# A change to a kernel

A Trainium2 kernel in raw Bass. Each change is traced through the code before it is run; then its result is given, and at the end why.

## The inputs

From the reference program:

~~~python
kernel_name = 'mk_flamingo_gated_d2_seqx_r8_74f243'
~~~

The reference program's inputs, by name, type and shape:

~~~text
x: float32 [32, 128, 128]
ctx_1024: float32 [32, 128, 128]
g_xattn: float32 [2]
g_ffn: float32 [2]
L0_xattn_Wq: float32 [128, 128]
L0_xattn_bq: float32 [128]
L0_xattn_Wk: float32 [128, 128]
L0_xattn_bk: float32 [128]
L0_xattn_Wv: float32 [128, 128]
L0_xattn_bv: float32 [128]
L0_xattn_Wo: float32 [128, 128]
L0_xattn_bo: float32 [128]
L0_ffn_wg1: float32 [128, 32]
L0_ffn_bg1: float32 [32]
L0_ffn_wg2: float32 [32, 40]
L0_ffn_bg2: float32 [40]
L0_ffn_We: float32 [20, 128, 128]
L0_ffn_be: float32 [20, 128]
L1_xattn_Wq: float32 [128, 128]
L1_xattn_bq: float32 [128]
L1_xattn_Wk: float32 [128, 128]
L1_xattn_bk: float32 [128]
L1_xattn_Wv: float32 [128, 128]
L1_xattn_bv: float32 [128]
L1_xattn_Wo: float32 [128, 128]
L1_xattn_bo: float32 [128]
L1_ffn_k0: bool [256, 512]
L1_ffn_k1: bool [512, 512]
L1_ffn_k2: bool [512, 128]
L1_ffn_s0: float32 []
L1_ffn_s1: float32 []
L1_ffn_s2: float32 []
~~~

## The kernel

This version passes the check below. Parts that the changes do not touch are left out, as marked.

~~~python
# ... lines 1 to 4 stand in the diff
F32 = mybir.dt.float32
F16 = mybir.dt.float16
BF16 = mybir.dt.bfloat16
U8 = mybir.dt.uint8
I32 = mybir.dt.int32
ALU = mybir.AluOpType
ACT = mybir.ActivationFunctionType
AX = mybir.AxisListType
SEQS, T, D = 32, 128, 128
GB = 4
GROUPS = SEQS // GB
W = GB * T
H, HD = 16, 8
QUADS, PLACES = 4, 4
# ... lines 19 to 26 left out
NEG = -1e30
EXTRA = 1
NE = 4
NE4 = 8
BUFS = 3
# ... lines 32 to 37 stand in the diff
        self.eng, self.sem, self.n, self.reg, self.stride = eng, sem, 0, None, 0
    def __call__(self, ins):
        self.later(ins)
# ... lines 41 to 44 left out
    def settle(self):
        self.eng.wait_ge(self.sem, self.n if self.reg is None else self.reg * self.stride + self.n)
# ... lines 47 to 51 left out
def build(nc, a, out):
    ctx = ExitStack()
    with ctx:
        def sb(name, shape, dt=F32):
            return ctx.enter_context(nc.sbuf_tensor(name, shape, dt))
# ... lines 57 to 60 left out
        X = sb("X", [T, SEQS + GB * EXTRA, D])
# ... lines 62 to 73 left out
        QS = [sb(f"QS{u}", [D, 4, W], F16) for u in range(2)]
        KS = [sb(f"KS{u}", [D, 4, W], F16) for u in range(2)]
        Qst = [sb(f"Qst{u}", [128, QUADS, W], F16) for u in range(BUFS)]
        Kst = [sb(f"Kst{u}", [128, QUADS, W], F16) for u in range(BUFS)]
        Vpad = [sb(f"Vpad{u}", [T, GB, VH, 32]) for u in range(BUFS)]
        Eq = [sb(f"Eq{k}", [T, QUADS, T]) for k in range(6)]
# ... lines 80 to 91 left out
        GT3 = sb("GT3", [128, GROUPS * W], BF16)
        xs = [Eq[k][:, :, :].rearrange("d i t -> d (i t)") for k in range(4)]
        xs_hi, xs_lo = ([tile[:, part, :] for tile in QS + KS] for part in range(2))
        We_hi = [Qst[0][:, k, :] for k in range(E // SPAN)]
        We_lo = [tile[:, 2, :] for tile in QS + KS]
        yT = sb("yT", [D, W])
        scratch = [XN2T[:, k * W:(k + 1) * W] for k in range(6)]
        zmin, zexp, zmax = ({"q": scratch[2 * k], "k": scratch[2 * k + 1]} for k in range(3))
        den = sb("den", [128, W])
        dens = [den[:, :], On[:, 1, :]]
        E4 = [tile[:, :, :] for tile in Eq] + [Oraw[:, k, :].rearrange("s (i t) -> s i t", i=PLACES) for k in range(2)]
        phiQ = [sb(f"phiQ{u}", [128, W]) for u in range(2)]
# ... lines 104 to 110 stand in the diff
        We = sb("We", [D, E, D])
        beR = sb("beR", [128, D])
        beres = sb("beres", [128, D])
        BE = sb("BE", [128, PARTS, D], BF16)
        bkcut = sb("bkcut", [128, D], BF16)
        BK = sb("BK", [128, D], BF16); ONES = sb("ONES", [128, T], BF16)
        k0 = sb("k0", [D, 2, FF], U8); k1 = sb("k1", [128, FC, FF], U8); k2 = sb("k2", [128, FC, D], U8)
        w0 = sb("w0", [D, FF], F16); w1 = sb("w1", [128, FC, FF], F16); w2 = sb("w2", [128, FC, D], F16)
# ... lines 119 to 125 stand in the diff
        xh, xl = Qst[0][:, 0, :], Qst[0][:, 1, :]
        u0h, u0l, u1h, u1l = (tile[:, :, :] for tile in Kst + Qst[1:2])
        M0, M1, PA0, PA1, PB0, PB1, PO0, PO1 = (bank(n) for n in ("M0", "M1", "PA0", "PA1", "PB0", "PB1", "PO0", "PO1"))
        PA, PB, PO = [PA0, PA1], [PB0, PB1], [PO0, PO1]
# ... lines 130 to 143 stand in the diff
            S[name] = sem(name)
        STACKED = [[sem(f"stacked{u}_quad{q}") for q in range(QUADS)] for u in range(BUFS)]
        PER_QUAD = 16 * 2
        STACKED4 = (GROUPS + 1) // BUFS * PER_QUAD
# ... lines 148 to 150 left out
        LN3 = LN2 + GROUPS
        LN4 = LN3 + GROUPS + EXTRA
        def known(n, least):
            return isinstance(n, int) and n < least
# ... lines 155 to 157 left out
        def uses(n):
            return n // BUFS + 1
# ... lines 160 to 168 left out
        def _(sp):
            xg = a["x"].rearrange("b t d -> t b d")
            sp.dma_start(X[:, 0:2 * GB, :], xg[:, 0:2 * GB, :]).then_inc(S["x_first"], 16)
            sp.dma_start(ctxg[0][:, :], a["ctxT"][:, 0:W]).then_inc(S["ctx0_in0"], 16)
            sp.dma_start(ctxg[1][:, :], a["ctxT"][:, W:2 * W]).then_inc(S["ctx0_in1"], 16)
# ... lines 174 to 179 left out
            sp.dma_start(X[:, 2 * GB:SEQS, :], xg[:, 2 * GB:SEQS, :]).then_inc(S["x_rest"], 16)
            def stack(dst, src, u, q):
                sp.dma_start(dst[u][:, q, :], src[32 * q:32 * q + 32, :, :]).then_inc(STACKED[u][q], 16)
            for n in range(-1, GROUPS + 1):
# ... lines 184 to 201 left out
                if n >= 0 and n + 2 < GROUPS:
                    sp.wait_ge(S["v_ps"], n + 1)
                    sp.dma_start(ctxg[n % 2][:, :], group(a["ctxT"], n + 2, W)).then_inc(S[f"ctx0_in{n % 2}"], 16)
# ... lines 205 to 207 left out
            sp.dma_start(ctxg[0][:, :], a["ctxT"][:, 0:W]).then_inc(S["ctx1_in0"], 16)
            sp.dma_start(ctxg[1][:, :], a["ctxT"][:, W:2 * W]).then_inc(S["ctx1_in1"], 16)
            def next_ctx(n, u):
                sp.wait_ge(S["k3_ps"], n)
                sp.dma_start(ctxg[1 - u][:, :], group(a["ctxT"], n + 1, W)).then_inc(S[f"ctx1_in{1 - u}"], 16)
            def linear_group(n, g, u):
# ... lines 214 to 223 left out
                sp.wait_ge(S["q3_hi"], n + 1)
                sp.wait_ge(S["q3_lo"], n + 1)
# ... lines 226 to 230 left out
            with sp.Fori(0, GROUPS) as n:
                sp.wait_ge(S["out_ready"], n + 1)
                sp.dma_start(og[:, bass.ds(n * GB, GB), :], X[:, bass.ds(n * GB, GB), :]).then_inc(S["out_done"], 16)
            sp.wait_ge(S["out_done"], 16 * GROUPS)
        @block.scalar
        def _(act):
            for dst, src in ((Wq0, "WqT0"), (Wk0, "WkT0"), (Wv0, "WvT0")):
                act.dma_start(dst[:, :], a[src]).then_inc(S["w_attn"], 16)
            for j, src in enumerate(("bq0", "bk0", "bv0")):
                act.dma_start(cols[:, j:j + 1], column(src)).then_inc(S["w_attn"], 16)
# ... lines 241 to 255 stand in the diff
                    act.wait_ge(S["q_ps"], n)
                nc.scalar.copy(xnT[:, :], M0[:, :]).then_inc(S["xnT_ready"], 1)
            def gate_input(n):
                act.wait_ge(S["t2_ps"], n + 1)
                nc.scalar.copy(group(XN2T, n, W), M0[:, :]).then_inc(S["t2_ready"], 1)
            def gate_gelu(n):
# ... lines 262 to 266 left out
                nc.scalar.activation(hT[0:HID, :], M0[0:HID, :], ACT.Gelu, bias=bg1[:, :]).then_inc(S["hid_ready"], 1)
            def gate_exp(n):
                act.wait_ge(S["lmax"], n + 1)
                nc.scalar.activation(PRB[:, :, :].rearrange("t s e -> t (s e)"), LOG[:, :, :].rearrange("t s e -> t (s e)"),
                                     ACT.Exp).then_inc(S["lexp"], 1)
            def weights_scaled(k):
# ... lines 273 to 275 left out
                nc.scalar.activation(span, span, ACT.Copy, scale=SCALE1).then_inc(S["we_scaled"], 1)
            def weights_high(k):
                act.wait_ge(S["we_scaled"], k + 1)
                if k == 0:
                    act.wait_ge(S["pb_ps"], (GROUPS - 1) * 16)
                nc.scalar.copy(We_hi[k].rearrange("d (e n) -> d e n", e=SPLIT), We[:, SPAN * k:SPAN * k + SPLIT, :])\
                  .then_inc(S["we_high"], 1)
            def gates_by_expert(n):
                act.wait_ge(S["gt_ps"], n + 1)
                nc.scalar.copy(group(GT3, n, W), M0[:, :]).then_inc(S["gt_ready"], 1)
            def queries_high(n):
                act.wait_ge(S["q_ps"], n + 1)
                if known(n, 1):
                    act.wait_ge(S["prep_q"], 1)
                else:
                    parts_read((n - 1) % BUFS, uses(n - 1) * PER_QUAD)
                nc.scalar.activation(QS[0][:, 0:3:2, :], M1[:, :].unsqueeze(1).broadcast_to([128, 2, W]),
                                     ACT.Identity, bias=cols[:, 5:6]).then_inc(S["q_hi"], 1)
            def keys_high(n):
                act.wait_ge(S["k_ps"], n + 1)
                nc.scalar.activation(KS[0][:, 0:2, :], M0[:, :].unsqueeze(1).broadcast_to([128, 2, W]),
                                     ACT.Identity, bias=cols[:, 1:2]).then_inc(S["k_hi"], 1)
            def values_by_token(n):
# ... lines 299 to 305 left out
                for i in range(PLACES):
                    at = 32 * i + HD * (i % 3)
# ... lines 308 to 327 left out
            def exponentials(n, pair):
                for c in (2 * pair, 2 * pair + 1):
                    done = n * 16 + c
# ... lines 331 to 385 left out
            def inputs_high(g, e):
                if e % SPAN < SPLIT:
# ... lines 388 to 390 left out
                    nc.scalar.copy(xs_hi[e % SPAN], xs[e % 4]).then_inc(S["xs_high"], 1)
            def mix_group(g, gates, inputs):
# ... lines 393 to 414 left out
                nc.scalar.activation(yT[:, :], PO0[:, :], ACT.Copy, scale=1 / (SCALE1 * SCALE1)).then_inc(S["y3_T"], 1)
# ... lines 416 to 424 left out
            def linear_group(n, g, u):
                def queries_sides():
                    act.wait_ge(S["q3_ps"], n + 1)
                    if n == 0:
                        act.wait_ge(S["prep_rest"], 2)
# ... lines 430 to 456 stand in the diff
                    act.wait_ge(S["k3_phi"], n + 1)
                    if known(n, 2):
# ... lines 459 to 462 left out
                    for i in range(PLACES):
                        at = 40 * i
                        last = nc.scalar.copy(
                            vout[:, :, 0:4 * D].rearrange("t b (q e) -> t b q e", e=D)[:, :, :, at:at + HD],
                            phiK[:, :, :].rearrange("t b (q e) -> t b q e", e=32)[:, :, :, 8 * i:8 * i + HD])
                    last.then_inc(S["k3_ready"], 1)
                def values_high():
                    act.wait_ge(S["v3_ps"], n + 1)
                    parts_read(u, stacked4(n - 2))
                    nc.scalar.activation(KS[u][:, 0:2, :], M0[:, :].unsqueeze(1).broadcast_to([128, 2, W]),
                                         ACT.Identity, bias=cols[:, 4:5]).then_inc(S["v3_hi"], 1)
                for p in range(8):
                    if g is not None:
                        c = 2 * p + 1
                        act.wait_ge(S["p4b_odd"], g * 8 + (p + 1))
                        if not (known(g, 1) and c < NE4):
# ... lines 479 to 505 stand in the diff
                nc.scalar.copy(xh[:, :], M0[:, :]).then_inc(S["x4_hi"], 1)
            def relu_hi(dst, ready, done, n, chunks=range(FC)):
                for f in chunks:
                    act.wait_ge(S[ready], n * FC + (f + 1))
                    nc.scalar.activation(dst[:, f, :], RING[f][:, :], ACT.Relu).then_inc(S[done], 1)
            def mlp_group(n, more):
# ... lines 512 to 515 left out
                if more:
                    ln_norm(n + 2, n + (LN4 + 2), "t4_ps", n + 2)
            x_hi(0)
            ln_norm(1, LN4 + 1, "t4_ps", 1)
# ... lines 520 to 523 left out
            relu_hi(u1h, "l2_ps", "u1_hi", GROUPS - 1)
        @block.gpsimd
        def _(pool):
# ... lines 527 to 540 stand in the diff
                return g_.affine_select(out=e, in_=e, compare_op=ALU.is_ge, fill=0.0, base=0,
                                        pattern=[[0, PLACES], [1, T]], channel_multiplier=-1)
            def power(i):
                pool.wait_ge(S["ln_var"], i + 1)
                if not known(i, 1):
                    pool.wait_ge(S["normed"], i)
                g_.tensor_tensor(rstd[:, :], veps[:, :], halfneg[:, :], ALU.pow).then_inc(S["ln_pow"], 1)
                pool.wait_ge(S["ln_pow"], i * 2 + 1)
                g_.tensor_tensor(moved[:, :], mv[:, :, 0], rstd[:, :], ALU.mult).then_inc(S["ln_pow"], 1)
                pool.wait_ge(S["ln_pow"], i * 2 + 2)
                g_.tensor_tensor(shift[:, :], zeroT[:, :], moved[:, :], ALU.subtract).then_inc(S["ln_rstd"], 1)
            pool.wait_ge(S["eps_const"], 1)
# ... lines 553 to 556 left out
            last.then_inc(S["kq_const"], 1)
# ... lines 558 to 563 left out
            ones.then_inc(S["vpad_clear"], 1)
            def xb_add(bias, g, used, ready):
                if not known(g, 1):
                    pool.wait_ge(S[used], g)
                g_.tensor_tensor(XB[:, :, :], group(X, g), bias[:, :].unsqueeze(1).broadcast_to([T, GB, D]), ALU.add)\
                  .then_inc(S[ready], 1)
            def mixture_constants():
# ... lines 571 to 573 left out
                g_.tensor_tensor(expert_rows[:, :], expert_rows[:, :], idf[:, 64:64 + E], ALU.add).then_inc(S["expert_rows"], 1)
                step(g_.iota(iotaI[:, :], [[-1, E]], base=E, channel_multiplier=0))
                g_.tensor_copy(rank[:, :], iotaI[:, :]).then_inc(S["moe_consts"], 1)
            def weights_low(k):
                if k == 0:
                    for q in range(QUADS):
                        pool.wait_ge(STACKED[(GROUPS - 1) % BUFS][q], uses(GROUPS - 1) * PER_QUAD)
                pool.wait_ge(S["we_high"], k + 1)
                g_.tensor_tensor(We_lo[k].rearrange("d (e n) -> d e n", e=SPLIT), We[:, SPAN * k:SPAN * k + SPLIT, :],
                                 We_hi[k].rearrange("d (e n) -> d e n", e=SPLIT), ALU.subtract).then_inc(S["we_split"], 1)
# ... lines 584 to 607 left out
            for s in range(SLOTS):
                n, p = divmod(s, 8)
                if s >= 8 + LEAD:
                    g, pair = divmod(s - 8 - LEAD, 8)
                    for c in (2 * pair, 2 * pair + 1):
                        pool.wait_ge(S["e_exp"], g * 16 + c + 1)
                        g_.affine_select(out=Eq[c % NE][:, :, :], in_=Eq[c % NE][:, :, :], compare_op=ALU.is_ge, fill=0.0,
                                         base=0, pattern=[[0, QUADS], [1, T]], channel_multiplier=-1)\
# ... lines 616 to 620 left out
                if p == 7 and 2 <= n:
                    if n == 2:
                        pool.wait_ge(S["prep_bo"], 1)
# ... lines 624 to 627 left out
            def mix_group(g, layer_norm=None, at=0):
                for e in range(E):
                    if layer_norm is not None and e == at:
                        power(layer_norm)
                    if e % SPAN < SPLIT:
                        pool.wait_ge(S["xs_high"], g * SPLITS + splits(e))
                        g_.tensor_tensor(xs_lo[e % SPAN], xs[e % 4], xs_hi[e % SPAN], ALU.subtract).then_inc(S["xs_low"], 1)
# ... lines 635 to 638 left out
            mix_group(GROUPS - 1, LN3, 6)
            def linear_group(n, g, u):
                def phi_q():
                    pool.wait_ge(S["q3_exp"], n + 1)
                    pool.wait_ge(S["q3_max"], n + 1)
                    if not known(n, 2):
                        pool.wait_ge(S["p4_den"], n - 1)
# ... lines 646 to 653 stand in the diff
                    if not known(n, 1):
                        pool.wait_ge(S["k3_ready"], n)
                        pool.wait_ge(S["z3_ps"], n)
                    g_.tensor_tensor(phiK[:, :, :].rearrange("t b d -> t (b d)"), zmax["k"], zexp["k"], ALU.add)\
                      .then_inc(S["k3_phi"], 1)
                for p in range(8):
# ... lines 660 to 674 stand in the diff
            attention_schedule(linear_group)
            xb_add(bo1, GROUPS - 1, "x3_ready", "p4_xb")
            with pool.Fori(LN4 + 1, LN4 + GROUPS) as n:
                power(n)
        @block.vector
        def _(dve):
            v = nc.vector
            step = Steps(dve, S["dve_step"])
            def ln_stats(i, at):
                src = group(X, i)
                if not known(at, 1):
                    dve.wait_ge(S["ln_rstd"], at)
                for b in range(GB):
                    last = v.bn_stats(stats[:, b, :], src[:, b, :])
                step(last)
                v.memset(veps[:, :], EPS)
                for b in range(GB):
                    last = v.bn_aggr(mv[:, b, :], stats[:, b, :])
                step(last)
# ... lines 694 to 699 stand in the diff
            s = float(1.0 / np.sqrt(np.float32(HD)))
            v.tensor_scalar_mul(Wq0[:, :], Wq0[:, :], s)
            v.tensor_scalar_mul(cols[:, 5:6], cols[:, 0:1], s).then_inc(S["prep_q"], 1)
            v.tensor_copy(bvrep[:, :], cols[:, 2:3].broadcast_to([D, T])).then_inc(S["bv_rep"], 1)
            def prepare_output():
                v.memset(X[:, SEQS:SEQS + GB, :], 0.0)
                v.memset(beR[:, :], 0.0)
                dve.wait_ge(S["tanh_done"], 1)
                dve.wait_ge(S["w_wo"], W_WO)
                dve.wait_ge(S["bo_ps"], 1)
                v.tensor_scalar_mul(Wo0[:, :], Wo0[:, :], tg[:, 0:1]).then_inc(S["prep_wo"], 1)
                step(v.tensor_tensor(bo0[:, :], bo0[:, :], PO1[:, 0:D], ALU.add))
# ... lines 712 to 718 stand in the diff
                step(v.tensor_scalar_mul(fac[:, 1:2], sg[:, 1:2], 0.25))
                step(v.tensor_tensor(w0[:, :], k0[:, 0, :], k0[:, 1, :], ALU.subtract))
                v.tensor_scalar_mul(w0[:, :], w0[:, :], sg[:, 2:3])
                v.tensor_scalar(w1[:, :, :], k1[:, :, :], fac[:, 1:2], fac[:, 2:3], ALU.mult, ALU.subtract)
                v.tensor_scalar(w2[:, :, :], k2[:, :, :], 2.0, -1.0, ALU.mult, ALU.add)
                step(v.tensor_tensor(sc[:, 0:2], sc[:, 0:2], sg[:, 0:2], ALU.mult))
                step(v.tensor_tensor(fac[:, 0:1], sc[:, 0:1], sc[:, 1:2], ALU.mult))
                step(v.tensor_tensor(fac[:, 0:1], fac[:, 0:1], sc[:, 2:3], ALU.mult))
                step(v.tensor_scalar(fac[:, 0:1], fac[:, 0:1], tg[:, 3:4], 32.0, ALU.mult, ALU.mult))
                step(v.tensor_scalar_mul(beR[:, :], beR[:, :], SCALE1))
                step(v.tensor_copy(BE[:, 0, :], beR[:, :]))
                step(v.tensor_tensor(beres[:, :], beR[:, :], BE[:, 0, :], ALU.subtract))
                step(v.tensor_copy(BE[:, 1, :], beres[:, :]))
# ... lines 732 to 738 stand in the diff
                v.tensor_copy(BK[0:1, :], bkcut[0:1, :])
                step(v.tensor_tensor(bk1[:, :], bk1[:, :], bkcut[:, :], ALU.subtract))
                step(v.tensor_copy(bkcut[:, :], bk1[:, :]))
                v.tensor_copy(BK[32:33, :], bkcut[32:33, :])
                step(v.tensor_tensor(bk1[:, :], bk1[:, :], bkcut[:, :], ALU.subtract))
                v.tensor_copy(BK[64:65, :], bk1[64:65, :]).then_inc(S["prep_rest"], 1)
            def by_token(g):
# ... lines 746 to 748 left out
                heads = lambda ps: ps[:, :].rearrange("t (b q r) -> t b q r", b=GB, q=QUADS)
                first, second = heads(M0), heads(M1)
# ... lines 751 to 755 left out
                v.tensor_tensor(Otok[:, :, :, 3, :], second[:, :, :, 0:HD],
                                rden[:, :, :, 3].unsqueeze(3).broadcast_to([T, GB, QUADS, HD]), ALU.mult).then_inc(S["o_tok"], 1)
# ... lines 758 to 765 left out
            def maxima(n, pair):
# ... lines 767 to 769 left out
                for j in range(2):
                    i = 2 * (pair % 2) + j
                    dve.wait_ge(S["pa_ps"], n * 16 + 2 * pair + j + 1)
                    v.reduce_max(rowmax[:, b, i, :], PA[j][:, :].rearrange("t (q s) -> t q s", q=QUADS), AX.X)\
                     .then_inc(S["pa_free"], 1)
            def maxima_split(n):
                dve.wait_ge(S["pa_free"], 16 * (n + 1))
# ... lines 777 to 911 left out
            def x_lo(n):
                dve.wait_ge(S["x4_hi"], n + 1)
                v.tensor_tensor(xl[:, :], M0[:, :], xh[:, :], ALU.subtract).then_inc(S["x4_lo"], 1)
            def add_y4(g):
                dve.wait_ge(S["p4_xb"], g + 1)
                dve.wait_ge(S["p4_y"], g + 1)
                v.tensor_tensor(group(X, g).rearrange("t b d -> t (b d)"), XB[:, :, :].rearrange("t b d -> t (b d)"),
                                M1[:, :], ALU.add).then_inc(S["x3_ready"], 1)
            def denominators(g, u):
                dve.wait_ge(S["z3_ps"], g + 1)
                v.tensor_tensor(dens[u], phiQ[u][:, :], M0[:, :], ALU.mult).then_inc(S["p4_den"], 1)
            def invert(g, u, lo, hi):
                dve.wait_ge(S["p4_eps"], g + 1)
                step.later(v.reciprocal(dens[u][:, lo * T:hi * T], dens[u][:, lo * T:hi * T]))
            def normalise4(g, u):
# ... lines 927 to 930 left out
                v.tensor_tensor(On[:, 0, :], dens[u], PO[u][:, :], ALU.mult).then_inc(S["p4_o"], 1)
            def linear_group(n, g, u):
                before = g is not None and not known(g, 1)
                def weigh(p):
# ... lines 935 to 938 left out
                    v.tensor_tensor(E4[c % NE4], RING[c % 4][:, :].rearrange("s (i t) -> s i t", i=PLACES),
                                    triT[:, :].unsqueeze(1).broadcast_to([T, PLACES, T]), ALU.mult)\
                     .then_inc(S["p4_aD"], 1)
                def values_low():
# ... lines 943 to 962 stand in the diff
                            ln_stats(0, LN4)
                        if p == 5:
                            ln_stats(1, LN4 + 1)
                        if p >= 6:
                            invert(g, 1 - u, 2 * p - 12, 2 * p - 10)
# ... lines 968 to 970 left out
            def relu_lo(dst, hi, hi_done, done, n, chunks=range(FC)):
                for f in chunks:
                    dve.wait_ge(S[hi_done], n * FC + (f + 1))
                    v.scalar_tensor_tensor(dst[:, f, :], RING[f][:, :], 0.0, hi[:, f, :], ALU.max, ALU.subtract)\
                     .then_inc(S[done], 1)
            relu_lo(u0l, u0h, "u0_hi", "u0_lo", 0)
            add_y4(GROUPS - 1)
            def mlp_out(n):
                dve.wait_ge(S["l3_ps"], n + 1)
                x = group(X, n).rearrange("t b d -> t (b d)")
                v.scalar_tensor_tensor(x, M1[:, :], fac[:, 0:1], x, ALU.mult, ALU.add).then_inc(S["out_ready"], 1)
# ... lines 982 to 997 left out
        def _(pe):
            mm = nc.tensor.matmul
            def transposes(dst, src, done):
                for b in range(GB):
                    last = nc.tensor.transpose(dst[:, b * T:(b + 1) * T], src[:, b, :], idf[:, :])
                last.then_inc(S[done], 1)
            def cols_of(b):
                return slice(b * T, (b + 1) * T)
            pe.wait_ge(S["pool_consts"], 1)
# ... lines 1007 to 1010 left out
            def place_scores(u, p):
                b, first = p // 2, 2 * (p % 2)
                for q in range(QUADS):
                    for j, done in enumerate(("p4b_even", "p4b_odd")):
                        rows = slice(32 * (first + j), 32 * (first + j) + 32)
# ... lines 1016 to 1024 left out
            def gate_transposes(n):
                pe.wait_ge(S["normed"], n + (LN2 + 1))
# ... lines 1027 to 1035 left out
            def gate_hidden(n):
# ... lines 1037 to 1042 left out
                mm(M0[0:HID, :], wg1[:, :], group(XN2T, n, W), start=True, stop=True).then_inc(S["hid_ps"], 1)
            def gate_logits(n):
# ... lines 1045 to 1052 left out
                for b in range(GB):
                    last = mm((M1 if known(n, 1) else PO1)[:, b * E:(b + 1) * E], hT[:, cols_of(b)], wg2[:, :], start=True, stop=True)
                last.then_inc(S["log_ps"], 1)
            def transpose_gates(n):
# ... lines 1057 to 1062 left out
                    pe.wait_ge(S["hid_ready"], n + 2)
                for b in range(GB):
                    last = mm(M0[:, cols_of(b)], G3[:, b, :], idb[:, :], start=True, stop=True)
# ... lines 1066 to 1102 stand in the diff
                    pe.wait_ge(S["v_ready"], n + 1)
                    if known(n, 1):
                        pe.wait_ge(S["prep_bo"], 1)
# ... lines 1106 to 1116 stand in the diff
                if known(n, 1):
                    pe.wait_ge(S["prep_q"], 1)
                elif known(n, 4):
# ... lines 1120 to 1122 left out
                mm(M1[:, :], Wq0[:, :], xnT[:, :], start=True, stop=True).then_inc(S["q_ps"], 1)
            def keys(n):
# ... lines 1125 to 1128 left out
                mm(M0[:, :], Wk0[:, :], ctxg[n % 2][:, :], start=True, stop=True).then_inc(S["k_ps"], 1)
# ... lines 1130 to 1136 left out
            def next_normalised(n):
                pe.wait_ge(S["normed"], n + 1)
# ... lines 1139 to 1178 left out
            def project_out(n):
                pe.wait_ge(S["o_norm"], n + 1)
                if known(n, 1):
                    pe.wait_ge(S["prep_wo"], 1)
# ... lines 1183 to 1185 left out
            pe.wait_ge(S["normed"], 1)
# ... lines 1187 to 1191 left out
            pe.wait_ge(S["bv_rep"], 1)
            mm(PO1[:, 0:D], bvrep[:, :], Wo0[:, :], start=True, stop=True).then_inc(S["bo_ps"], 1)
            for s in range(SLOTS + 1):
# ... lines 1195 to 1216 left out
                    out_by_token(n - 2)
                if p == 7 and 2 <= n:
# ... lines 1219 to 1227 stand in the diff
                if e == 0:
                    pe.wait_ge(S["gt_ready"], g + 1)
                if not (known(g, 1) and e < 4):
                    pe.wait_ge(S["xs_ready"], g * E + (e - 3))
                mm(RING[e % 4][:, :], SELE[:, e, :], group(GT3, g, W), start=True, stop=True).then_inc(S["bc_ps"], 1)
            def mix_group(g, more, inputs):
# ... lines 1234 to 1239 left out
                for e in range(E):
# ... lines 1241 to 1250 left out
                    if not more and e == 14:
                        pe.wait_ge(S["normed"], LN3 + 1)
                        transposes(M0, xn, "t3_ps")
                    k, j = divmod(e, SPAN)
                    if j < SPLIT:
# ... lines 1256 to 1262 left out
                        mm(PO0[:, :], We_hi[k][:, own], xs_lo[j], start=False, stop=False).then_inc(S["xs_used"], 1)
                    else:
                        pe.wait_ge(S["xs_ready"], g * E + (e + 1))
                        mm(PO0[:, :], We[:, e, :], xs[e % 4], start=False, stop=e == E - 1).then_inc(S["xs_used"], 1)
# ... lines 1267 to 1280 left out
            pe.wait_ge(S["pa_free"], GROUPS * 16)
# ... lines 1282 to 1292 left out
            def linear_group(n, g, u):
                ug = 1 - u
                def queries_values():
                    pe.wait_ge(S["t3_ready"], n + 1)
                    if known(n, 1):
                        pe.wait_ge(S["x2_ready"], GROUPS)
# ... lines 1299 to 1304 stand in the diff
                def keys():
                    pe.wait_ge(S["q3_max"], n + 1)
                    pe.wait_ge(S["q3_min"], n + 1)
                    mm(M1[:, :], ONES[:, :], BK[:, :].unsqueeze(1).broadcast_to([128, GB, D]), start=True, stop=False)
                    for b in range(GB):
                        last = mm(M1[:, cols_of(b)], ctxg[u][:, cols_of(b)], Wk1[:, :], start=False, stop=b == GB - 1)
                    last.then_inc(S["k3_ps"], 1)
# ... lines 1312 to 1317 left out
                def next_transposed():
                    pe.wait_ge(S["normed"], n + (LN3 + 1))
                    pe.wait_ge(S["p4_den"], n)
                    transposes(M0, xn, "t3_ps")
                def scores(p):
                    if p == 0:
                        for q in range(QUADS):
                            pe.wait_ge(STACKED[ug][q], stacked4(g))
# ... lines 1326 to 1329 left out
                def weigh_keys(g, ug, pair):
                    for m in (2 * pair, 2 * pair + 1):
                        b, i = m // 4, m % 4
                        pe.wait_ge(S["p4_aP" if m % 2 else "p4_aD"], g * 8 + (pair + 1))
# ... lines 1334 to 1346 left out
                for p in range(8):
# ... lines 1348 to 1352 left out
                    if p == 0 and n is not None:
                        next_transposed()
                    if p == 1 and n is not None:
# ... lines 1356 to 1364 stand in the diff
                        pe.wait_ge(S["p4_den"], GROUPS)
                        transposes(M0, xn, "t4_ps")
                if n is None:
                    for p in range(8 - PAIRS_BEHIND, 8):
                        weigh_keys(g, ug, p)
            def linear_out(g, keys_read):
                pe.wait_ge(S["p4_o"], g + 1)
                pe.wait_ge(S["k3_min"], keys_read)
# ... lines 1373 to 1379 left out
            def mlp_first(n):
                pe.wait_ge(S["x4_lo"], n + 1)
                for f in range(FC):
# ... lines 1383 to 1386 left out
                    mm(RING[f][:, :], w0[:, cols_f], xl[:, :], start=False, stop=True).then_inc(S["l1_ps"], 1)
# ... lines 1388 to 1395 left out
            def mlp_third(n):
                pe.wait_ge(S["u1_lo"], n * FC + FC)
                if known(n, 1):
                    pe.wait_ge(S["x3_ready"], GROUPS)
# ... lines 1400 to 1447 left out
~~~

## The check

Each version is built for the chip and then run in the instruction-level simulator with its race detector on. The run must end, and the outputs must be finite and agree with the reference within bounds. A version can fail by a data race, a semaphore race, a deadlock, NaN or inf, wrong values, a read of memory that it has not written, or a refusal by the build. The simulator fills memory that was never written with NaN and refuses most reads of bytes that still belong to an earlier tile.

## Change 1, to the kernel above

~~~diff
--- before.py
+++ after.py
@@ -1,4 +1,5 @@
 from contextlib import ExitStack
+import math
 import numpy as np
 import concourse.bass as bass
 from concourse import mybir
@@ -32,6 +33,7 @@
 LEAD = 4
 SLOTS = 8 * GROUPS + LEAD + 8
 VH = 16
+ROWS = 32
 SCALE1 = 32.0
 class Steps:
     def __init__(self, eng, sem):
@@ -104,7 +106,7 @@
         phiK = sb("phiK", [T, GB, D])
         Wq0 = sb("Wq0", [D, D]); Wk0 = sb("Wk0", [D, D]); Wv0 = sb("Wv0", [D, D]); Wo0 = sb("Wo0", [D, D])
         Wq1 = sb("Wq1", [D, D]); Wk1 = sb("Wk1", [D, D]); Wv1 = sb("Wv1", [D, D]); Wo1 = sb("Wo1", [D, D])
-        cols = sb("cols", [128, 8])
+        cols = sb("cols", [128, 10])
         bvrep = sb("bvrep", [D, T])
         bo0 = sb("bo0", [T, D]); bo1 = sb("bo1", [T, D]); bk1 = sb("bk1", [T, D])
         wg1 = sb("wg1", [D, HID]); bg1 = sb("bg1", [HID, 1]); wg2 = sb("wg2", [HID + 1, E])
@@ -119,7 +121,9 @@
         gates = sb("gates", [128, 4]); tg = sb("tg", [128, 4])
         sc = sb("sc", [128, 3]); sg = sb("sg", [128, 3]); fac = sb("fac", [128, 3])
         idf = sb("idf", [128, 128]); idb = sb("idb", [128, 128], BF16); idh = sb("idh", [128, 128], F16)
-        maskA = sb("maskA", [T, T], BF16)
+        later_keys = sb("later_keys", [T, ROWS], BF16); later_rows = sb("later_rows", [T, PLACES * (T + ROWS)], BF16)
+        unit = sb("unit", [T, ROWS]); place = sb("place", [T, 1])
+        rampI = sb("rampI", [T, ROWS], I32); ramp = sb("ramp", [T, 2, ROWS])
         triT = sb("triT", [T, T])
         SELE = sb("SELE", [128, E, 128], BF16); expert_rows = sb("expert_rows", [128, E])
         iotaI = sb("iotaI", [T, E], I32); rank = sb("rank", [T, E])
@@ -130,14 +134,14 @@
         RING = [PB0, PB1, PA0, PA1]
         S = {}
         for name in ("x_first x_rest w_attn w_rest w_wo gates_in "
-                     "pool_consts expert_rows vpad_clear kq_const eps_const prep_q prep_wo prep_bo tanh_done bv_rep bo_ps "
+                     "pool_consts mask_consts expert_rows vpad_clear kq_const eps_const prep_q prep_wo prep_bo tanh_done bv_rep bo_ps "
                      "ctx0_in0 ctx0_in1 ctx1_in0 ctx1_in1 ln_var ln_pow ln_rstd normed dve_step pool_step "
                      "xnT_ps xnT_ready q_ps q_hi q_lo k_ps k_hi k_lo v_ps v_ready "
                      "pa_ps pa_free m_split m_ps m_T m_in0 m_in1 m_in2 "
                      "pb_ps e_exp e_masked pv_done o_raw ot_ps o_tok on_ps o_norm y_ps x1_ready xb_ready "
                      "t2_ps t2_ready hid_ps hid_ready log_ps lmax lexp gates_done moe_consts "
                      "gt_ps gt_ready bc_ps xs_ready xs_high xs_low xs_used we_scaled we_high we_split y3_T y3_tps x2_ready prep_rest "
-                     "t3_ps t3_ready q3_ps q3_min q3_exp q3_max q3_phi q3_hi q3_wide q3_lo "
+                     "t3_ps t3_ready q3_ps q3_min q3_exp q3_max q3_phi q3_hi q3_lo "
                      "v3_ps v3_hi v3_lo k3_ps k3_min k3_exp k3_max k3_phi k3_ready z3_ps vclear "
                      "p4b_even p4b_odd p4_aD p4_cp p4_aP p4_pv p4_den p4_eps p4_o p4_y x3_ready p4_xb "
                      "t4_ps x4_hi x4_lo l1_ps u0_hi u0_lo l2_ps u1_hi u1_lo l3_ps out_ready out_done").split():
@@ -241,15 +245,16 @@
             def parts_read(u, count):
                 for q in range(QUADS):
                     act.wait_ge(STACKED[u][q], count)
-            def ln_norm(i, at, read, reads):
+            def ln_norm(i, at, read, reads, lo=0, hi=GB):
                 act.wait_ge(S["ln_rstd"], at + 1)
                 if reads is not None:
                     act.wait_ge(S[read], reads)
                 src = group(X, i)
-                for b in range(GB):
+                for b in range(lo, hi):
                     last = nc.scalar.activation(xn[:, b, :], src[:, b, :], ACT.Identity, bias=shift[:, b:b + 1],
                                                 scale=rstd[:, b:b + 1])
-                last.then_inc(S["normed"], 1)
+                if hi == GB:
+                    last.then_inc(S["normed"], 1)
             def normalised_t(n, count):
                 act.wait_ge(S["xnT_ps"], count)
                 if not known(n, 1):
@@ -430,27 +435,24 @@
                     else:
                         act.wait_ge(S["q3_phi"], n)
                     nc.scalar.activation(zmin["q"], M1[:, :], ACT.Relu, bias=cols[:, 6:7], scale=-1.0).then_inc(S["q3_min"], 1)
-                    nc.scalar.activation(zmax["q"], M1[:, :], ACT.Relu, bias=cols[:, 3:4]).then_inc(S["q3_max"], 1)
+                    nc.scalar.activation(zmax["q"], M1[:, :], ACT.Relu, bias=cols[:, 8:9], scale=SCALE1)\
+                      .then_inc(S["q3_max"], 1)
                 def queries_exp():
                     act.wait_ge(S["q3_min"], n + 1)
-                    if n:
-                        act.wait_ge(S["q3_lo"], n)
-                    nc.scalar.activation(zexp["q"], zmin["q"], ACT.Exp, scale=-1.0).then_inc(S["q3_exp"], 1)
+                    nc.scalar.activation(zexp["q"], zmin["q"], ACT.Exp, bias=cols[:, 9:10], scale=-1.0).then_inc(S["q3_exp"], 1)
                 def q_hi():
                     act.wait_ge(S["q3_phi"], n + 1)
-                    nc.scalar.activation(QS[u][:, 0:3:2, :], phiQ[u][:, :].unsqueeze(1).broadcast_to([128, 2, W]), ACT.Copy,
-                                         scale=SCALE1).then_inc(S["q3_hi"], 1)
-                    nc.scalar.activation(zexp["q"], phiQ[u][:, :], ACT.Copy, scale=SCALE1).then_inc(S["q3_wide"], 1)
-                def keys_sides():
+                    nc.scalar.copy(QS[u][:, 0:3:2, :], phiQ[u][:, :].unsqueeze(1).broadcast_to([128, 2, W]))\
+                      .then_inc(S["q3_hi"], 1)
+                def keys_max():
                     act.wait_ge(S["k3_ps"], n + 1)
                     if n:
                         act.wait_ge(S["k3_phi"], n)
-                    nc.scalar.activation(zmin["k"], M1[:, :], ACT.Relu, scale=-1.0).then_inc(S["k3_min"], 1)
                     nc.scalar.activation(zmax["k"], M1[:, :], ACT.Relu).then_inc(S["k3_max"], 1)
                 def keys_exp():
                     act.wait_ge(S["k3_min"], n + 1)
-                    nc.scalar.activation(zexp["k"], zmin["k"], ACT.Exp, scale=-1.0).then_inc(S["k3_exp"], 1)
-                def denominators_eps():
+                    nc.scalar.activation(zexp["k"], zmin["k"], ACT.Exp).then_inc(S["k3_exp"], 1)
+                def denominators_eps(n, u):
                     act.wait_ge(S["p4_den"], n + 1)
                     nc.scalar.activation(dens[u], dens[u], ACT.Identity, bias=cols[:, 7:8]).then_inc(S["p4_eps"], 1)
                 def place_keys():
@@ -479,27 +481,29 @@
                             act.wait_ge(S["p4_pv"], g * 16 + (c + 1 - NE4))
                         nc.scalar.copy(E4[c % NE4].rearrange("s i t -> s (i t)"), RING[c % 4][:, :])\
                           .then_inc(S["p4_cp"], 1)
+                    if p == 0 and g is not None:
+                        denominators_eps(g, 1 - u)
                     if n is None:
                         if p == 4:
                             ln_norm(0, LN4, None, None)
                         continue
-                    if p == 0 and not known(n, 1):
+                    if p == 0 and n:
                         linear_t(n, n + 1)
                     if p == 1:
                         queries_sides()
+                    if p == 2:
                         values_high()
-                    if p == 2:
                         queries_exp()
                     if p == 3:
+                        keys_max()
+                        ln_norm(n + 1, n + (LN3 + 1), "t3_ps", n + 1, 0, 2)
+                    if p == 4:
                         q_hi()
-                        keys_sides()
-                    if p == 4:
                         keys_exp()
+                    if p == 5:
+                        ln_norm(n + 1, n + (LN3 + 1), "t3_ps", n + 1, 2, GB)
                     if p == 6:
                         place_keys()
-                    if p == 7:
-                        denominators_eps()
-                        ln_norm(n + 1, n + (LN3 + 1), "t3_ps", n + 1)
             attention_schedule(linear_group)
             def x_hi(n):
                 act.wait_ge(S["t4_ps"], n + 1)
@@ -527,14 +531,12 @@
             g_ = nc.gpsimd
             step = Steps(pool, S["pool_step"])
             g_.memset(idf[:, :], 0.0)
-            g_.memset(maskA[:, :], 0.0)
             step(g_.memset(triT[:, :], 1.0))
             step(g_.affine_select(out=idf[:, :], in_=idf[:, :], compare_op=ALU.not_equal, fill=1.0, base=0,
                                   pattern=[[-1, 128]], channel_multiplier=1))
-            g_.affine_select(out=maskA[:, :], in_=maskA[:, :], compare_op=ALU.is_ge, fill=NEG, base=0,
-                             pattern=[[-1, T]], channel_multiplier=1)
             g_.affine_select(out=triT[:, :], in_=triT[:, :], compare_op=ALU.is_ge, fill=0.0, base=0,
                              pattern=[[1, T]], channel_multiplier=-1)
+            g_.iota(rampI[:, :], [[1, ROWS]], base=0, channel_multiplier=0)
             g_.tensor_copy(idb[:, :], idf[:, :])
             g_.tensor_copy(idh[:, :], idf[:, :]).then_inc(S["pool_consts"], 1)
             def mask_causal(e):
@@ -646,8 +648,7 @@
                     g_.tensor_tensor(phiQ[u][:, :], zmax["q"], zexp["q"], ALU.add).then_inc(S["q3_phi"], 1)
                 def queries_low():
                     pool.wait_ge(S["q3_hi"], n + 1)
-                    pool.wait_ge(S["q3_wide"], n + 1)
-                    g_.tensor_tensor(QS[u][:, 1, :], zexp["q"], QS[u][:, 0, :], ALU.subtract).then_inc(S["q3_lo"], 1)
+                    g_.tensor_tensor(QS[u][:, 1, :], phiQ[u][:, :], QS[u][:, 0, :], ALU.subtract).then_inc(S["q3_lo"], 1)
                 def phi_k():
                     pool.wait_ge(S["k3_exp"], n + 1)
                     pool.wait_ge(S["k3_max"], n + 1)
@@ -660,15 +661,16 @@
                     if g is not None:
                         pool.wait_ge(S["p4_cp"], g * 8 + (p + 1))
                         mask_causal(E4[(2 * p + 1) % NE4]).then_inc(S["p4_aP"], 1)
-                    if p == 2 and n is not None:
+                    if p == 1 and n is not None:
+                        power(n + (LN3 + 1))
+                    if p == 2 and g is not None and g:
+                        xb_add(bo1, g - 1, "x3_ready", "p4_xb")
+                    if p == 3 and n is not None:
                         phi_q()
-                    if p == 3 and not known(g, 1) and g is not None:
-                        xb_add(bo1, g - 1, "x3_ready", "p4_xb")
-                    if p == 4 and n is not None:
+                    if p == 5 and n is not None:
+                        phi_k()
+                    if p == 6 and n is not None:
                         queries_low()
-                        phi_k()
-                    if p == 5 and n is not None:
-                        power(n + (LN3 + 1))
                     if p == 3 and n is None:
                         power(LN4)
             pool.wait_ge(S["prep_rest"], 1)
@@ -694,6 +696,20 @@
                 v.tensor_tensor(veps[:, :], veps[:, :], mv[:, :, 1], ALU.add).then_inc(S["ln_var"], 1)
             v.memset(halfneg[:, :], -0.5)
             v.memset(zeroT[:, :], 0.0).then_inc(S["eps_const"], 1)
+            v.memset(later_rows[:, :], 0.0)
+            dve.wait_ge(S["pool_consts"], 1)
+            step(v.reduce_sum(unit[:, :], idf[:, :].rearrange("p (c k) -> p k c", k=ROWS), AX.X))
+            v.tensor_copy(ramp[:, 0, :], rampI[:, :])
+            step(v.tensor_copy(ramp[:, 1, :], rampI[:, :]))
+            step(v.memset(ramp[:, 1, ROWS - 1:ROWS], -1.0))
+            step(v.tensor_tensor(ramp[:, 1, :], ramp[:, 1, :], unit[:, :], ALU.mult))
+            step(v.reduce_sum(place[:, :], ramp[:, 1, :], AX.X))
+            v.tensor_scalar(later_keys[:, :], ramp[:, 0, :], place[:, :], NEG, ALU.is_gt, ALU.mult)
+            v.tensor_copy(later_rows[:, :].rearrange("p (c z) -> p c z", z=T + ROWS)[:, :, 0:ROWS - 1],
+                           unit[:, 0:ROWS - 1].unsqueeze(1).broadcast_to([T, PLACES, ROWS - 1]))
+            for c in range(1, PLACES):
+                filled = v.tensor_copy(later_rows[:, c * T:c * T + ROWS * c], unit[:, ROWS - 1:ROWS].broadcast_to([T, ROWS * c]))
+            filled.then_inc(S["mask_consts"], 1)
             dve.wait_ge(S["x_first"], 16)
             ln_stats(0, 0)
             dve.wait_ge(S["w_attn"], W_ATTN)
@@ -712,7 +728,7 @@
                 v.tensor_scalar_mul(bo0[:, :], bo0[:, :], tg[:, 0:1]).then_inc(S["prep_bo"], 1)
             def prepare_rest():
                 dve.wait_ge(S["w_rest"], W_REST)
-                v.tensor_scalar(Wo1[:, :], Wo1[:, :], tg[:, 1:2], 1 / SCALE1, ALU.mult, ALU.mult)
+                v.tensor_scalar_mul(Wo1[:, :], Wo1[:, :], tg[:, 1:2])
                 v.tensor_scalar_mul(bo1[:, :], bo1[:, :], tg[:, 1:2]).then_inc(S["prep_rest"], 1)
                 v.tensor_scalar_mul(sg[:, 2:3], sg[:, 0:1], 2.0)
                 v.tensor_scalar_mul(fac[:, 2:3], sg[:, 1:2], 0.125)
@@ -732,7 +748,9 @@
                 step(v.tensor_tensor(beres[:, :], beres[:, :], BE[:, 1, :], ALU.subtract))
                 step(v.tensor_copy(BE[:, 2, :], beres[:, :]))
                 v.tensor_scalar_mul(cols[:, 6:7], cols[:, 3:4], -1.0)
-                v.memset(cols[:, 7:8], 1e-6)
+                v.memset(cols[:, 7:8], SCALE1 * 1e-6)
+                v.tensor_scalar_mul(cols[:, 8:9], cols[:, 3:4], SCALE1)
+                v.memset(cols[:, 9:10], math.log(SCALE1))
                 v.memset(ONES[:, :], 1.0)
                 v.memset(BK[:, :], 0.0)
                 step(v.tensor_copy(bkcut[:, :], bk1[:, :]))
@@ -943,20 +961,30 @@
                     dve.wait_ge(S["v3_hi"], n + 1)
                     v.scalar_tensor_tensor(KS[u][:, 2, :], M0[:, :], cols[:, 4:5], KS[u][:, 0, :], ALU.add, ALU.subtract)\
                      .then_inc(S["v3_lo"], 1)
+                def keys_min():
+                    dve.wait_ge(S["k3_ps"], n + 1)
+                    if n:
+                        dve.wait_ge(S["k3_exp"], n)
+                    v.tensor_scalar_min(zmin["k"], M1[:, :], 0.0).then_inc(S["k3_min"], 1)
                 for p in range(8):
                     if g is not None:
                         weigh(p)
-                    if p == 2 and n is not None:
+                    if p == 0 and n is not None:
+                        ln_stats(n + 1, n + (LN3 + 1))
+                    if before and p == 1:
+                        invert(g - 1, u, 0, 1)
+                        invert(g - 1, u, 1, 2)
+                    if before and p == 2:
+                        invert(g - 1, u, 2, 3)
+                    if p == 3 and n is not None:
                         values_low()
-                    if before and p < 4:
-                        invert(g - 1, u, p, p + 1)
+                        keys_min()
                     if before and p == 4:
+                        invert(g - 1, u, 3, 4)
                         normalise4(g - 1, u)
-                    if p == 5 and n is not None:
-                        ln_stats(n + 1, n + (LN3 + 1))
-                    if before and p == 6:
+                    if before and p == 7:
                         add_y4(g - 1)
-                    if p == 6 and n is not None:
+                    if p == 7 and n is not None:
                         denominators(n, u)
                     if n is None:
                         if p == 1:
@@ -1066,37 +1094,48 @@
                 last.then_inc(S["gt_ps"], 1)
             PAIRS_BEHIND = 2
             def masked(n, pair):
-                for j in range(2):
-                    done = n * 16 + 2 * pair + j
+                done = n * 16 + 2 * pair
+                if done == 0:
+                    pe.wait_ge(S["mask_consts"], 1)
+                else:
+                    pe.wait_ge(S["pa_free"], done)
+                for c in range(PLACES):
+                    for j in range(2):
+                        i = 2 * (pair % 2) + j
+                        rows = slice(ROWS * i, ROWS * i + ROWS)
+                        mm(PA[j][:, :].rearrange("t (q s) -> t q s", q=QUADS)[:, :, ROWS * c:ROWS * c + ROWS],
+                           later_rows[rows, c * T:c * T + T], later_keys[rows, :].unsqueeze(1).broadcast_to([ROWS, QUADS, ROWS]),
+                           start=c == 0, stop=False, tile_position=(rows.start, 0))
+            def maxima_score(n, pair, q, j):
+                u, b, i = n % BUFS, pair // 2, 2 * (pair % 2) + j
+                rows = slice(ROWS * i, ROWS * i + ROWS)
+                last = mm(PA[j][:, q * T:(q + 1) * T], Qst[u][rows, q, cols_of(b)], Kst[u][rows, q, cols_of(b)],
+                          start=False, stop=q == QUADS - 1, tile_position=(rows.start, 0))
+                if q == QUADS - 1:
+                    last.then_inc(S["pa_ps"], 1)
+            def key_score(n, pair, q, j):
+                u, b, i = n % BUFS, pair // 2, 2 * (1 - pair % 2) + j
+                rows = slice(ROWS * i, ROWS * i + ROWS)
+                last = mm(PB[j][:, q * T:(q + 1) * T], Kst[u][rows, q, cols_of(b)], Qst[u][rows, q, cols_of(b)],
+                          start=True, stop=True, tile_position=(rows.start, 0))
+                if q == QUADS - 1:
+                    last.then_inc(S["pb_ps"], 1)
+            def slot_scores(maxima, keys):
+                if maxima and maxima[1] == 0:
+                    for q in range(QUADS):
+                        pe.wait_ge(STACKED[maxima[0] % BUFS][q], uses(maxima[0]) * PER_QUAD)
+                if keys:
+                    if keys[1] == 0:
+                        pe.wait_ge(S[f"m_in{keys[0] % BUFS}"], uses(keys[0]) * 64)
+                    done = keys[0] * 16 + 2 * keys[1]
                     if done >= 2:
-                        pe.wait_ge(S["pa_free"], done - 1)
-                    mm(PA[j][:, :], idb[:, :], maskA[:, :].unsqueeze(1).broadcast_to([T, QUADS, T]), start=True, stop=False)
-            def maxima_scores(n, pair):
-                u, b, first = n % BUFS, pair // 2, 2 * (pair % 2)
-                if pair == 0:
-                    for q in range(QUADS):
-                        pe.wait_ge(STACKED[u][q], uses(n) * PER_QUAD)
+                        pe.wait_ge(S["e_exp"], done)
                 for q in range(QUADS):
                     for j in range(2):
-                        rows = slice(32 * (first + j), 32 * (first + j) + 32)
-                        last = mm(PA[j][:, q * T:(q + 1) * T], Qst[u][rows, q, cols_of(b)], Kst[u][rows, q, cols_of(b)],
-                                  start=False, stop=q == QUADS - 1, tile_position=(rows.start, 0))
-                        if q == QUADS - 1:
-                            last.then_inc(S["pa_ps"], 1)
-            def key_scores(n, pair):
-                u, b, first = n % BUFS, pair // 2, 2 * (pair % 2)
-                if pair == 0:
-                    pe.wait_ge(S[f"m_in{u}"], uses(n) * 64)
-                done = n * 16 + 2 * pair
-                if done >= 2:
-                    pe.wait_ge(S["e_exp"], done)
-                for q in range(QUADS):
-                    for j in range(2):
-                        rows = slice(32 * (first + j), 32 * (first + j) + 32)
-                        last = mm(PB[j][:, q * T:(q + 1) * T], Kst[u][rows, q, cols_of(b)], Qst[u][rows, q, cols_of(b)],
-                                  start=True, stop=True, tile_position=(rows.start, 0))
-                        if q == QUADS - 1:
-                            last.then_inc(S["pb_ps"], 1)
+                        if maxima:
+                            maxima_score(*maxima, q, j)
+                        if keys:
+                            key_score(*keys, q, j)
             def weigh_values(n, pair):
                 b = pair // 2
                 if pair == 0:
@@ -1106,11 +1145,11 @@
                     else:
                         pe.wait_ge(S["o_raw"], n)
                 for j in range(2):
-                    c, i = 2 * pair + j, 2 * (pair % 2) + j
+                    c, i = 2 * pair + j, 2 * (1 - pair % 2) + j
                     pe.wait_ge(S["e_masked"], n * 16 + c + 1)
                     for q in range(QUADS):
                         last = mm(PO[i // 3][32 * q:32 * q + 32, cols_of(b)], Vpad[n % BUFS][:, b, PLACES * q + i, :],
-                                  Eq[c % NE][:, q, :], start=i % 3 == 0, stop=i >= 2, tile_position=(0, 32 * q))
+                                  Eq[c % NE][:, q, :], start=i >= 2, stop=i % 2 == 1, tile_position=(0, 32 * q))
                     last.then_inc(S["pv_done"], 1)
             def queries(n):
                 pe.wait_ge(S["xnT_ready"], n + 1)
@@ -1219,9 +1258,7 @@
                     out_by_feature(n - 2)
                 if n < GROUPS:
                     masked(n, p)
-                    maxima_scores(n, p)
-                if 8 + LEAD <= s < SLOTS:
-                    key_scores(*divmod(s - 8 - LEAD, 8))
+                slot_scores((n, p) if n < GROUPS else None, divmod(s - 8 - LEAD, 8) if 8 + LEAD <= s < SLOTS else None)
                 if 9 + LEAD <= s:
                     weigh_values(*divmod(s - 9 - LEAD, 8))
             def spread_gate(g, e):
@@ -1299,6 +1336,8 @@
                     else:
                         pe.wait_ge(S["k3_min"], n)
                         pe.wait_ge(S["k3_max"], n)
+                    if n >= 3:
+                        pe.wait_ge(S["x3_ready"], n - 2)
                     mm(M1[:, :], Wq1[:, :], xnT[:, :], start=True, stop=True).then_inc(S["q3_ps"], 1)
                     pe.wait_ge(S[f"ctx1_in{u}"], (n // 2 + 1) * 16)
                     mm(M0[:, :], Wv1[:, :], ctxg[u][:, :], start=True, stop=True).then_inc(S["v3_ps"], 1)
@@ -1356,9 +1395,9 @@
                         queries_values()
                     if p == 2 and n is not None:
                         keys()
-                    if p == 5 and not known(g, 1):
+                    if p == 6 and not known(g, 1):
                         linear_out(g - 1, GROUPS if n is None else n + 1)
-                    if p == 6 and n is not None:
+                    if p == 7 and n is not None:
                         key_sums()
                     if p == 6 and n is None:
                         pe.wait_ge(S["normed"], LN4 + 1)
~~~

### Trace

1. Diff, in order.
- `math` and `ROWS` are added, and `cols` grows to 10 columns.
- `maskA` becomes `later_keys`, `later_rows`, `unit`, `place`, `rampI` and `ramp`.
- Semaphore `mask_consts` comes and `q3_wide` goes.
- ACT: `ln_norm` splits by lo/hi. `zmax["q"]` and the query exp are scaled by 32. `zmin["k"]` leaves ACT. `denominators_eps(g, 1-u)` moves to p 0, and several p positions move.
- Pool: an iota replaces the mask, `queries_low` reads `phiQ`, and its order changes.
- DVE: builds the mask constants, drops 1/32 from Wo1, writes cols 6 to 9, adds `keys_min`, and changes its order.
- PE: row-tiled mask into PA, interleaved scores, key places `2*(1-pair%2)+j`, new start flags on PO, an `x3_ready` wait, and `linear_out` and `key_sums` one p later.

2. Mask values. `unit[p,k]` sums idf over four chunks, giving 1 where p%32==k. `ramp[:,1,:]` is 0..30 then -1, so `place` is p%32, or -1 for residue 31. `later_keys[p,s]` is NEG where s > place, and row 31 is all NEG. `later_rows` has 4*160 = 640 columns. Column 160c+r equals 128c+(32c+r), so query t=32c+r selects row r. The fill `c*T : c*T+ROWS*c` gives every t below 32c row 31. For c=3 it covers 384..479, with the diagonal at 480..510. Query residue 31 keeps zeros, and no key in its chunk is later. The memset covers the rest. The mask is exactly s > t.

3. Are the constants ordered? `rampI` is written by Pool before the copy that increments `pool_consts`, and DVE waits for that. `unit`, both ramp halves, the -1 memset, the product and `place` are each followed by a `step` before their readers. The memset of `later_rows` precedes several of those steps. The diagonal and fill ranges are disjoint. PE waits `mask_consts` at done == 0, which the last DVE copy raises. This closes.

4. Accumulation in PA. For c=0, `start=True` clears the bank over all four quadrants. c=1..3 find clear bits on their own columns and overwrite, and the scores then add with `start=False`. The Trainium skill's PSUM page says two different row tiles may not write one bank at once. Pair 0 uses tile 0 into PA0 and tile 32 into PA1, for mask and score alike. Key pair s-12 has the parity of s, so its tiles are 64 and 96 into PB0 and PB1. The next pair changes tiles, but `pe.wait_ge(S["pa_free"], done)` and `e_exp` >= done come first. No bank gets two row tiles in flight.

5. PO flags. Pair 0 now gives i=2 (PO0, start) and i=3 (PO1, start and stop). Pair 1 gives i=0 (PO0, neither) and i=1 (PO0, stop). PO0 is thus cleared once per b, then added to twice. Vpad is indexed with the same i, and scores for c come from the rows of that i, so heads match. Copies of PO0 are in omitted lines. Had they waited for fewer than 16 `pv_done` per group, i=1 as the last product would matter, but that is not shown.

6. Could `slot_scores` deadlock, since maxima now stand behind the key waits? At s=13 it waits `e_exp` >= 2, which comes from PB written in slot 12. Eq reuse needs `pv_done` of a pair weighed in earlier slots. At s=12 `m_in0` needs group 0's maxima, finished in slots 0..7. Where the transposes and copies of the maxima sit is left out. The four-slot lead gives room, and no printed cycle exists.

7. Scaling. `zmax` = relu(32q+32b), and `zexp` = exp(-zmin+ln 32), so phiQ is 32·phi. The denominator and eps are both times 32, and PO carries 32 through QS. The quotient has no factor, so Wo1 without 1/32 is right. For keys, min(k,0) followed by plain exp equals the old form. cols 8 and 9 are written before the last `prep_rest`, and ACT waits for 2 at n == 0.

8. Scratch reuse. The `q3_lo` wait is gone from `queries_exp`, but `queries_low` no longer reads `zexp["q"]`, and `queries_sides` waited `q3_phi` >= n. `keys_min` waits `k3_exp` >= n before rewriting `zmin["k"]`. `zexp["k"]` is covered by the `k3_phi` wait in `keys_max`. `phiQ[u]` is rewritten after `p4_den` >= n-1, ACT's read in `q_hi` is finished through `q3_hi`, and Pool's own read in `queries_low` through the `ln_pow` waits in `power`. This holds.

9. M1. Iteration n: queries at p 1, keys at p 2, `linear_out(n-2)` at p 6, `add_y4(n-2)` at DVE p 7. For n=3, queries need add_y4(0), done in iteration 2, and the wait is `x3_ready` >= 1. For n=7 it is 5, meaning group 4, written in iteration 6. Correct. `linear_out` waits `k3_min`. Whether `k3_max` is waited too is in lines left out, and it matters, because `k3_min` does not cover ACT's read.

10. M1 read by two engines. `keys_max` (ACT) and `keys_min` (DVE) both wait only `k3_ps` >= n+1 and read M1, with nothing ordering them. The PSUM page says ACT and DVE reads of one bank and quadrant at once do collide on silicon. As a memory race this is read against read, writing separate scratch. It counts only if the simulator checks bank conflicts between reads, which the printed text leaves open.

11. Layer norm. DVE p 0 runs stats, Pool p 1 `power`, ACT p 3 tiles 0..1 and p 5 tiles 2..3 with `normed`. The next `power` waits `normed` >= i, so rstd and shift stay intact between halves. xn is freed by `t3_ps` >= n+1 from PE p 0. n=7 reads the zeroed extra group.

12. Denominators. Iteration n: DVE p 7 makes den(n), and ACT p 0 of the next adds eps. DVE inverts it one iteration later at p 1, 1, 2 and 4, then normalises. In the tail, ACT p 0 adds eps for g=7 before `invert` at p 6. PE p 6 needs `p4_o` from DVE p 4. `key_sums` at p 7 needs `k3_phi` from Pool p 5. No wait points forward.

13. Space grows by about 1.6 KiB per partition, and the total cannot be formed. Operands are ordinary DVE and PE forms. An integer n is presumed for `n >= 3`.

14. The forecast is a pass. The riskiest new access is the shared read of M1, ordered against PE's rewrite by the `k3_min` and `k3_max` waits in `queries_values`. What remains against it is a bank conflict between the two reads, then the unseen waits in `linear_out` and on PO0.

Verdict before the run: it passes the check (chance of passing: 69 in 100).

### Result

The version failed with a data race.

~~~text
PsumBankConflict: PSUM bank conflict (core 0): Activation READ(M1) and the earlier DVE READ(M1) both use PSUM bank 1, partitions 0-31, and nothing orders them: the earlier instruction is DVE instruction #821 and engine Activation is only synchronized with DVE instructions through #809.
Prior Instruction I-4158 : DVE TensorScalarPtr wait:S[k3_ps]>=1 out=[dt.float32@XN2T_set+512:[[4096, 128], [1, 512]]] in=[dt.float32@M1_set:[[512, 128], [1, 512]], 0] op0=AluOpType.min reverse0=False op1=AluOpType.bypass reverse1=False apply_transpose=False is_tensor_scalar_addr=False is_scalar_tensor_tensor=False is_tensor_tensor_scan=False negate_second_output=False  update:S[k3_min]++1
Current Instruction I-1407 : ACT Activation wait:S[k3_ps]>=1 out=[dt.float32@XN2T_set+2560:[[4096, 128], [1, 512]]] in=[dt.float32@M1_set:[[512, 128], [1, 512]], 0, 1, 0] func=ActivationFunctionType.Relu  update:S[k3_max]++1
~~~

## Trying a fix

Step 10 found it: DVE #821, `keys_min`, and the Activation Relu in `keys_max` each wait only for `k3_ps` >= 1, then read M1, bank 1. Activation knows DVE through #809. Waiting for `k3_max` in `keys_min` orders the pair and makes `k3_min` cover both reads.

~~~diff
--- before.py
+++ after.py
@@ -966,4 +966,5 @@
                     if n:
                         dve.wait_ge(S["k3_exp"], n)
+                    dve.wait_ge(S["k3_max"], n + 1)
                     v.tensor_scalar_min(zmin["k"], M1[:, :], 0.0).then_inc(S["k3_min"], 1)
                 for p in range(8):
~~~

ACT finishes its M1 read before DVE starts its own in every iteration. No cycle shows: `keys_max` at p 3 needs `k3_ps` and the previous `k3_phi`, while `keys_exp`, which needs `k3_min`, comes at p 4. PE's next write waits for both counts, so the next `k3_max` increment follows this wait. No space is added. The main risk is a later fault hidden by this early stop, in the shifted `linear_out`, `key_sums` or tail, where some lines are left out. Chance of passing: 77 in 100.

The patched version passed the check.

The run confirms that the added wait closes the conflict and that the check meets no further fault; the patched version was not run on a chip. The patch cures it, giving up the overlap of the two M1 reads. The forecast says "PE's next write waits for both counts". That holds as printed for the first two groups, whose next write is in `queries_values`. From the third group on (`n` = 2) that write is in `linear_out`, where only the `k3_min` wait is printed; with the patch it covers both reads.

## Why change 1 failed

The deciding rule, in the message and on the Trainium skill's PSUM page, is that two engines may not touch one bank and quadrant at once, reads against reads included. In the starting kernel both reads stood in `keys_sides` on ACT, one engine's strict FIFO, so no two engines met in the bank. That page reports error 1004 and wrong data for overlapping ScalarE and VectorE reads, so a chip would likely be harmed.

The trace in hindsight. Step 10 found the pair and then let it go: "It counts only if the simulator checks bank conflicts between reads, which the printed text leaves open." The PSUM page counts reads against reads as collisions, so the pair was a fault on the chip whatever the simulator checks, and the step should have ended as the finding.

Step 14 then called the shared read "ordered against PE's rewrite by the `k3_min` and `k3_max` waits". Those waits protect M1 from PE's later write and say nothing about DVE against ACT, which is the order that was missing.

Step 9's worry about `k3_max` in `linear_out` rests on lines left out, and the failing run does not bear on it. In the patched version `k3_min` rises only after `k3_max`, so the printed wait is enough there.

To carry over. When a change moves one of two reads of a PSUM bank and quadrant to another engine, look for a semaphore, or a chain of them, from one reader's end to the other's start; a common wait on the PE producer orders neither, and two reads collide as a read and a write do.
